# A change to a kernel

A Trainium2 kernel in raw Bass. Each change is traced through the code before it is run; then its result is given, and at the end why.

## The inputs

From the reference program:

~~~python
kernel_name = 'mk_recurrent_d2_jaxref_r8_03f8a8'
~~~

The reference program's inputs, by name, type and shape:

~~~text
L0_attn_x: float32 [8, 512, 128]
L0_attn_Wz: float32 [128, 128]
L0_attn_bz: float32 [128]
L0_attn_Wx: float32 [128, 128]
L0_attn_bx: float32 [128]
L0_attn_WB: float32 [128, 16]
L0_attn_bB: float32 [16]
L0_attn_WC: float32 [128, 16]
L0_attn_bC: float32 [16]
L0_attn_Wdt: float32 [128, 128]
L0_attn_bdt: float32 [128]
L0_attn_A_log: float32 [128, 16]
L0_attn_Wout: float32 [128, 128]
L0_attn_bout: float32 [128]
L0_ffn_router_w: float32 [8, 128]
L0_ffn_w1_w: float32 [8, 512, 128]
L0_ffn_w1_b: float32 [8, 512]
L0_ffn_w2_w: float32 [8, 128, 512]
L0_ffn_w2_b: float32 [8, 128]
L0_ffn_wg_w: float32 [8, 512, 128]
L0_ffn_wg_b: float32 [8, 512]
L1_attn_WQ: float32 [128, 128]
L1_attn_WK: float32 [128, 128]
L1_attn_WV: float32 [128, 128]
L1_ffn_w_ln1: float32 [128]
L1_ffn_Wq: float32 [128, 1024]
L1_ffn_Wkva: float32 [128, 48]
L1_ffn_Wkvb: float32 [16, 512]
L1_ffn_Wo: float32 [1024, 128]
L1_ffn_w_ln2: float32 [128]
L1_ffn_Wgate: float32 [128, 8]
L1_ffn_expert_bias: float32 [8]
L1_ffn_Wg: float32 [8, 128, 64]
L1_ffn_Wu: float32 [8, 128, 64]
L1_ffn_Wd: float32 [8, 64, 128]
L1_ffn_sWg: float32 [1, 128, 64]
L1_ffn_sWu: float32 [1, 128, 64]
L1_ffn_sWd: float32 [1, 64, 128]
~~~

## The kernel

This version passes the check below. Parts that the changes do not touch are left out, as marked.

~~~python
from contextlib import ExitStack
import numpy as np
import concourse.bass as bass
from concourse import mybir
ALU = mybir.AluOpType
ACT = mybir.ActivationFunctionType
AX = mybir.AxisListType.X
F32 = mybir.dt.float32
BF16 = mybir.dt.bfloat16
F32R = mybir.dt.float32r
U32 = mybir.dt.uint32
P = 128
B, L = 8, 512
J = L // P
# ... lines 15 to 30 left out
WEIGHTS = [
    ("ident", [P, P]), ("sel_bc", [96, 32]), ("mask", [P, P]), ("mask_t", [P, P]), ("cos", [P, L]), ("sin", [P, L]),
# ... lines 33 to 36 left out
    ("before", [P, P]), ("ones", [P, P]), ("steps", [P, T]), ("tiles", [P, NT]),
# ... lines 38 to 42 left out
SETUP_ONLY = {"sel_bc", "mask", "mask_t", "wq_nope_t", "wkvb_t", "wo_nope", "a_log", "bexp"}
# ... lines 44 to 47 left out
def two_layers(nc, x, w, out, xs, ys):
    with ExitStack() as ctx:
# ... lines 50 to 60 left out
        bank = [ctx.enter_context(nc.psum_tensor(f"bank{i}", [P, 2, L], F32)) for i in range(4)]
        def bk(i):
            return bank[i // 2][:, i % 2, :]
# ... lines 64 to 73 left out
        scan = scan_tiles(nc, ctx)
        sel_bc = sb("sel_bc16", [96, 32, P], BF16)
# ... lines 76 to 87 left out
        with ExitStack() as own:
# ... lines 89 to 93 left out
            with nc.Block() as block:
                @block.sync
                def _(sp):
# ... lines 97 to 105 left out
                def _(dve):
# ... lines 107 to 116 left out
                    nc.vector.tensor_copy(sel_bc[:], c["sel_bc"][:].unsqueeze(2).to_broadcast([96, 32, P]))
# ... lines 118 to 140 left out
                def _(act):
# ... lines 142 to 144 left out
                def _(pe):
# ... lines 146 to 183 left out
class Scan:
    def __init__(self, nc, t, c, bk, s):
        self.nc, self.t, self.c, self.bk, self.s = nc, t, c, bk, s
# ... lines 187 to 191 left out
        mm, v, s, c, bk = self.nc.tensor.matmul, self.v, self.s, self.c, self.bk
# ... lines 193 to 200 left out
    def spread(self, pe, n):
        mm, v, s, bk = self.nc.tensor.matmul, self.v, self.s, self.bk
# ... lines 203 to 208 left out
        mm(bk(6), self.t["sel_bc"][:, n, :], v["bc16"][:], start=True, stop=True)
        mm(bk(7), self.t["sel_bc"][:, NS + n, :], v["bc16"][:], start=True, stop=True).then_inc(s["sc_spread"], 1)
    def project_out(self, pe):
        mm, v, s = self.nc.tensor.matmul, self.v, self.s
# ... lines 213 to 251 left out
    def split_bc(self, dve):
        ve, v, s = self.nc.vector, self.v, self.s
        self.link = link = chain_of(dve, s["sc_dve_chain"])
        dve.wait_ge(s["sc_bc32"], 1)
        link(ve.tensor_tensor(v["r1"][:], v["bc32"][:], v["bc16"][:], ALU.subtract))
        ve.tensor_copy(v["bc16"][32:64, :], v["r1"][32:64, :])
        link(ve.tensor_copy(v["mid"][:], v["r1"][:]))
        link(ve.tensor_tensor(v["r2"][:], v["r1"][:], v["mid"][:], ALU.subtract))
        ve.tensor_copy(v["bc16"][64:96, :], v["r2"][64:96, :]).then_inc(s["sc_bc16"], 1)
# ... lines 261 to 290 left out
def route(nc, sems_of_stage, bk, c, x, xs, t):
    xn_t_all, eps = t["xn_t_all"], t["eps"]
    taken = []
    with ExitStack() as own:
# ... lines 295 to 321 left out
        scan = Scan(nc, t, c, bk, s)
        x_v = x.rearrange("b (j p) d -> b p j d", p=P)
        with nc.Block() as block:
            @block.sync
            def _(sp):
# ... lines 327 to 332 left out
                for name, _ in WEIGHTS:
# ... lines 334 to 338 left out
            def _(pe):
# ... lines 340 to 364 left out
            def _(act):
# ... lines 366 to 381 left out
            def _(pool):
# ... lines 383 to 396 left out
            def _(dve):
# ... lines 398 to 456 left out
                scan.split_bc(dve)
# ... lines 458 to 463 left out
def experts0(nc, sems_of_stage, bk, c, xs, ys, t):
    wexp, bias16, ones16, expert_of = c["wexp"], t["bias16"], t["ones16"], t["expert_of"]
    taken = []
    with ExitStack() as own:
# ... lines 468 to 477 left out
        with nc.Fori(0, PASSES) as b:
            with nc.Block() as block:
                @block.sync
                def _(sp):
# ... lines 482 to 491 left out
                def _(pe):
# ... lines 493 to 540 left out
                def _(act):
# ... lines 542 to 563 left out
                def _(dve):
# ... lines 565 to 602 left out
def layer1(nc, sems_of_stage, bk, bank, c, x, ys, out, t):
    vaug, wvo = t["vaug"], t["wvo"]
    taken = []
    with ExitStack() as own:
# ... lines 607 to 672 left out
        scan = Scan(nc, t, c, bk, s)
# ... lines 674 to 680 left out
        def gather(pool, batch):
            nc.gpsimd.tensor_copy(slot_now[:], t["slot2"][:, :, bass.ds(batch * J, J)])
            nc.gpsimd.tensor_copy(gate_now[:], t["gate2"][:, :, bass.ds(batch * J, J)]).then_inc(s["slot_copied"], 1)
            pool.wait_ge(s["slot_copied"], 1)
            for j in range(J):
                for k in range(2):
                    nc.gpsimd.indirect_dma_start(
                        out=expert_out[:, k, j, :], out_offset=None, in_=ys,
                        in_offset=bass.IndirectOffsetOnAxis(ap=slot_now[:, k, j:j + 1], axis=0)).then_inc(rows_gathered, 16)
# ... lines 690 to 705 left out
            link(v.tensor_tensor(grow0, t["scan"]["rows"][:], grow0, ALU.mult))
# ... lines 707 to 711 left out
            for j in range(J):
                last = v.bn_aggr(mv[:, j, :], stats[:, j, :])
            last.then_inc(s["var_ready"], 1)
        def inverse_roots(pool, link):
            g_ = nc.gpsimd
            pool.wait_ge(s["var_ready"], 1)
            link(g_.tensor_scalar(spread2[:], mv[:, :, 1], EPS, None, ALU.add))
            g_.tensor_tensor(rstd[:], spread2[:], t["minus_half"][:], ALU.pow).then_inc(s["rstd_ready"], 1)
            pool.wait_ge(s["rstd_ready"], 1)
            link(g_.tensor_tensor(spread2[:], rstd[:], rstd[:], ALU.mult))
            link(g_.tensor_tensor(spread2[:], spread2[:], mv[:, :, 1], ALU.mult))
            link(g_.tensor_scalar(spread2[:], spread2[:], EPS, None, ALU.add))
            g_.tensor_tensor(rrms[:], spread2[:], t["minus_half"][:], ALU.pow).then_inc(s["rrms_ready"], 1)
        def norm_rows(dve):
            v = nc.vector
            dve.wait_ge(s["rstd_ready"], 1)
            for j in range(J):
                last = v.tensor_scalar(xn[:, j, :], xt_next[:, j, :], mv[:, j, 0:1], rstd[:, j:j + 1], ALU.subtract, ALU.mult)
            last.then_inc(s["xn_ready"], 1)
            dve.wait_ge(s["xn_ready"], 1)
            dve.wait_ge(s["rrms_ready"], 1)
            v.tensor_tensor(xr[:], xn[:], rrms[:].unsqueeze(2).to_broadcast([P, J, P]), ALU.mult).then_inc(s["xr_ready"], 1)
        def rows_to_t(o_, rows, sem):
            for j in range(J):
                last = nc.tensor.transpose(bk(o_)[:, j * P:(j + 1) * P], rows[:, j, :], c["ident"][:])
            last.then_inc(s[sem], 1)
        def turn_norms(pe):
            pe.wait_ge(s["xn_ready"], 1)
            rows_to_t(7, xn, "xnt_psum")
            pe.wait_ge(s["xr_ready"], 1)
            rows_to_t(6, xr, "xrt_psum")
        def take_norms(act):
            act.wait_ge(s["xnt_psum"], 1)
            nc.scalar.activation(xn_t[:], bk(7), ACT.Copy)
            act.wait_ge(s["xrt_psum"], 1)
            nc.scalar.activation(xr_t[:], bk(6), ACT.Copy, scale=c["ln1"][:])
        with nc.Block() as block:
            @block.sync
            def _(sp):
                fetch_x(0)
            @block.gpsimd
            def _(pool):
                gather(pool, 0)
                inverse_roots(pool, chain_of(pool, s["pool_chain"]))
            @block.vector
            def _(dve):
                link = chain_of(dve, s["dve_chain"])
                combine(dve, link, 16 * 2 * J)
                end_layer0(dve, link)
                norm_rows(dve)
            @block.tensor
            def _(pe):
                turn_norms(pe)
            @block.scalar
            def _(act):
                silu0(act)
                take_norms(act)
        nc.all_engine_barrier(sems_to_clear=span(taken))
        with nc.Fori(0, B) as b:
            with nc.Block() as block:
                @block.sync
                def _(sp):
                    sp.wait_ge(s["xt_ready"], 1)
                    fetch_x(b + 1)
                    def maximum_rows(p):
                        sp.wait_ge(s["nmt_ready"], p + 1)
                        sp.wait_ge(s["low_ready"], p + 1)
                        for parity in range(2):
                            row = 64 * parity + KD - 1
                            sp.dma_start(q_stack[row:row + 1, p % 4, parity, :].bitcast(F32),
                                         neg_max_t[parity:parity + 1, p % 2, :].bitcast(F32)).then_inc(row_in[p], 16)
                    maximum_rows(0)
                    for p in range(HP):
                        if p + 1 < HP:
                            maximum_rows(p + 1)
                    sp.wait_ge(s["out_ready"], 1)
                    sp.dma_start(out[bass.ds(b, 1)].rearrange("o (j p) d -> (o p) j d", p=P), macc[:]).then_inc(s["stored"], 16)
                    sp.wait_ge(s["stored"], 16)
                @block.tensor
                def _(pe):
# ... lines 792 to 797 stand in the diff
                        last = mm(bk(4)[:, j * P:(j + 1) * P], xn_t[:, j * P:(j + 1) * P], c["wv1"][:], start=True, stop=True)
                    last.then_inc(s["qkv_psum"], 1)
                    mm(bk(0), c["wk"][:], xr_t[:], start=True, stop=True)
                    mm(bk(1), c["wk_swap"][:], xr_t[:], start=True, stop=True).then_inc(s["kproj_psum"], 1)
                    for j in range(J):
                        last = mm(bk(5)[:, j * LAT:(j + 1) * LAT], xr_t[:, j * P:(j + 1) * P], c["wlat"][:], start=True, stop=True)
                    last.then_inc(s["lat_psum"], 1)
                    scan.project(pe, "dt")
                    scan.project(pe, "bc")
                    def query(p):
                        if p <= 1:
                            pe.wait_ge(s["rope_used"], p + 1)
                        else:
                            pe.wait_ge(s["nmt_ready"], p - 1)
                        cols = slice(p * P, (p + 1) * P)
                        mm(bk(0), c["wq"][:, cols], xr_t[:], start=True, stop=True)
                        mm(bk(1), c["wq_swap"][:, cols], xr_t[:], start=True, stop=True).then_inc(s["q_psum"], 1)
                    def maxima(p, g):
                        if g == 0:
                            if p + 1 < HP:
                                pe.wait_ge(s["rope_used"], p + 3)
                            else:
                                pe.wait_ge(s["nmt_ready"], p)
                            if p == 0:
                                pe.wait_ge(s["kh_ready"], 1)
                            pe.wait_ge(s["high_ready"], p + 1)
                        for parity in range(2):
                            if g > 0:
                                pe.wait_ge(s["max_used"], 6 * p + 2 * g + parity - 1)
                            for i, at in groups[g]:
                                n = (i + 1) * P
                                rows = slice(64 * parity, 64 * parity + KD - 1)
                                dst = bank[0][:, parity, at:at + n]
                                mm(dst, q_stack[rows, p % 4, parity, i * P:(i + 1) * P], k_high[rows, 0:n], start=True, stop=False)
                                last = mm(dst[:, i * P:n], t["ident16"][:], t["mask16"][:], start=False, stop=True)
                            last.then_inc(s["max_psum"], 1)
                    def turn_maxima(p):
                        pe.wait_ge(s["max_used"], 6 * (p + 1))
                        for i in range(J):
                            last = tr(bk(0)[0:2, i * P:(i + 1) * P], neg_max[:, p % 2, i, :], ident[:])
                        last.then_inc(s["nmt_psum"], 1)
                    def scores(n):
                        p, kg = divmod(n, KG)
                        if kg == 0:
                            pe.wait_ge(row_in[p], 32)
                        if n == 0:
                            pe.wait_ge(s["k_ready"], 1)
                            pe.wait_ge(s["pt_ready"], J)
                        else:
                            pe.wait_ge(s["p_ready"], n)
                        for kt, at in key_groups[kg]:
                            for parity in range(2):
                                dst = bank[1][:, parity, at:at + L - kt * P]
                                query_t = q_stack[:, p % 4, parity, kt * P:L]
                                mm(dst, k_high[:, kt * P:(kt + 1) * P], query_t, start=True, stop=False)
                                mm(dst, k_low[:, kt * P:(kt + 1) * P], query_t, start=False, stop=False)
                                last = mm(dst[:, 0:P], t["ident16"][:], t["mask_t16"][:], start=False, stop=True)
                        last.then_inc(s["st_psum"], 1)
                    def weigh(n, parity):
                        p, kg = divmod(n, KG)
                        g = p // 2
                        if parity == 0:
                            pe.wait_ge(s["p_ready"], n + 1)
                            if n == 2 * KG:
                                pe.wait_ge(s["s1_ready"], 1)
                            elif n % (2 * KG) == 0 and g >= 2:
                                pe.wait_ge(s["yn_ready"], g - 1)
                        slot = 32 * (2 * (p % 2) + parity)
                        for kt, at in key_groups[kg]:
                            last = mm(quad_bank(g)[slot:slot + 32, kt * P:L], vaug[:, kt, :],
                                      probs[:, n % 3, parity, at:at + L - kt * P], start=(kt == 0), stop=(kg == KG - 1))
                        if parity == 1:
                            last.then_inc(s["av_done"], 1)
                    def denominators(g):
                        pe.wait_ge(s["o_ready"], g + 1)
                        for j in range(J):
                            last = mm(quad_bank(g)[:, 4 * j:4 * j + 4], o[:, g, j * P:(j + 1) * P], c["sel_den"][:],
                                      start=True, stop=True)
                        last.then_inc(s["den_psum"], 1)
                    def spread_reciprocals(g):
                        pe.wait_ge(s["wide_ready"], g + 1)
                        for j in range(J):
                            last = tr(quad_bank(g)[:, j * P:(j + 1) * P], rec_wide[:, j, :], ident[:])
                        last.then_inc(s["rec_psum"], 1)
                    query(0)
                    pe.wait_ge(s["qk_ready"], 2)
                    for i in range(J):
                        if i == 2:
                            pe.wait_ge(s["v_ready"], 1)
                        if i == 3:
                            pe.wait_ge(s["vaug_ready"], 1)
                        mm(bk(2 + i)[:, 0:(i + 1) * P], q1[:, i * P:(i + 1) * P], k1[:, 0:(i + 1) * P], start=True, stop=False)
                        mm(bk(2 + i)[:, i * P:(i + 1) * P], t["ident16"][:], t["mask16"][:], start=False,
                           stop=True).then_inc(s["s1_psum"], 1)
                    query(1)
                    maxima(0, 0)
                    scan.project(pe, "z")
                    maxima(0, 1)
                    maxima(0, 2)
                    turn_maxima(0)
                    query(2)
                    pe.wait_ge(s["p1_ready"], J)
                    for k in range(J):
                        for i in range(k, J):
                            last = tr(bk(2 + k)[:, i * P:(i + 1) * P], p1[:, i, k * P:(k + 1) * P], ident[:])
                        last.then_inc(s["pt_psum"], 1)
                    maxima(1, 0)
                    scan.project(pe, "x")
                    pe.wait_ge(s["pt_ready"], J)
                    for i in range(J):
                        for k in range(i + 1):
                            last = mm(bk(4)[:, i * P:(i + 1) * P], p1_t[:, k, i * P:(i + 1) * P], v1[:, k, :],
                                      start=(k == 0), stop=(k == i))
                    last.then_inc(s["av1_psum"], 1)
                    for p in range(HP):
                        first = KG * p
                        scores(first)
                        scan.spread(pe, 2 * p)
                        if p + 1 < HP:
                            maxima(p + 1, 1)
                        if p >= 1:
                            weigh(first - 1, 0)
                            weigh(first - 1, 1)
                        scores(first + 1)
                        if p + 1 < HP:
                            maxima(p + 1, 2)
                        weigh(first, 0)
                        if p + 1 < HP:
                            turn_maxima(p + 1)
                        weigh(first, 1)
                        scores(first + 2)
                        if p + 3 < HP:
                            query(p + 3)
                        if p % 2 == 0 and p >= 2:
                            denominators(p // 2 - 1)
                        scan.spread(pe, 2 * p + 1)
                        weigh(first + 1, 0)
                        weigh(first + 1, 1)
                        if p + 2 < HP:
                            maxima(p + 2, 0)
                        if p % 2 == 1 and p >= 3:
                            spread_reciprocals((p - 3) // 2)
                    weigh(KG * HP - 1, 0)
                    weigh(KG * HP - 1, 1)
                    denominators(3)
                    for g in range(4):
                        if g == 3:
                            spread_reciprocals(3)
                        pe.wait_ge(s["yn_ready"], g + 1)
                        if g == 0:
                            pe.wait_ge(s["p_ready"], KG * HP)
                        for j in range(J):
# ... lines 950 to 955 stand in the diff
                    for j in range(J):
                        last = mm(bk(5)[:, j * E:(j + 1) * E], xm_t[:, j * P:(j + 1) * P], c["router1"][:], start=True, stop=True)
                    last.then_inc(s["logits_ready"], 1)
                    def up(n):
                        if n >= 3:
                            pe.wait_ge(s["hm1_ready"], n - 2)
                        a_ = 2 * (n % 3)
                        cols = slice(n * P, (n + 1) * P)
                        mm(bk(a_), c["wg1"][:, cols], xm_t[:], start=True, stop=True).then_inc(s["g1_psum"], 1)
                        if n == 2:
                            pe.wait_ge(s["logits_used"], 1)
                        mm(bk(a_ + 1), c["wu1"][:, cols], xm_t[:], start=True, stop=True).then_inc(s["u1_psum"], 1)
                    for n in range(MT + 1):
                        up(n)
                    pe.wait_ge(s["hm1_ready"], 3)
                    pe.wait_ge(s["gates_ready"], 1)
                    for j in range(J):
                        last = tr(bk(4)[0:E, j * P:(j + 1) * P], gates[:, j, :], ident[:])
                    last.then_inc(s["gates_psum"], 1)
                    pe.wait_ge(s["hm1_ready"], MT + 1)
                    pe.wait_ge(s["gates_t_ready"], 1)
                    for n in range(MT):
                        mm(bk(n), c["sel_comb"][:, n * P:(n + 1) * P], gates_t[:], start=True, stop=True).then_inc(s["comb_psum"], 1)
                    pe.wait_ge(s["sc_done"], 1)
                    turn_norms(pe)
                    pe.wait_ge(s["hm_ready"], MT)
                    for j in range(J):
                        for n in range(MT + 1):
# ... lines 984 to 989 stand in the diff
                    act.wait_ge(s["qkv_psum"], 1)
                    af(q1[:], bk(2), ACT.Copy).then_inc(s["qk_ready"], 1)
                    af(k1[:], bk(3), ACT.Copy).then_inc(s["qk_ready"], 1)
                    scan.take_bc(act)
                    act.wait_ge(s["kk_ready"], 1)
                    af(k_high[:], kk[:], ACT.Copy).then_inc(s["kh_ready"], 1)
                    def high_parts(p):
                        act.wait_ge(s["q_ready"], p + 1)
                        if p >= 4:
                            act.wait_ge(s["st_psum"], KG * (p - 3))
                        for parity in range(2):
                            rows = slice(64 * parity, 64 * parity + 64)
                            last = af(q_stack[rows, p % 4, parity, :], q[rows, p % 2, :], ACT.Copy)
                        last.then_inc(s["high_ready"], 1)
                    def take_maxima(p):
                        act.wait_ge(s["nmt_psum"], p + 1)
                        if p >= 2:
                            act.wait_ge(row_in[p - 2], 32)
                        af(neg_max_t[:, p % 2, :], bk(0)[0:2, :], ACT.Copy).then_inc(s["nmt_ready"], 1)
                    def take_quad(g):
                        act.wait_ge(s["av_done"], 2 * KG * (g + 1))
                        af(o[:, g, :], quad_bank(g), ACT.Copy).then_inc(s["o_ready"], 1)
                    def exponentials(n):
                        act.wait_ge(s["st_psum"], n + 1)
                        if n >= 3:
                            act.wait_ge(s["av_done"], n - 2)
                        width = sum(L - kt * P for kt, _ in key_groups[n % KG])
                        af(probs[:, n % 3, :, 0:width], bank[1][:, :, 0:width], ACT.Exp, scale=0.125).then_inc(s["p_ready"], 1)
                    high_parts(0)
                    act.wait_ge(s["max1_ready"], 1)
                    for i in range(J):
                        af(p1[:, i, 0:(i + 1) * P], bk(2 + i)[:, 0:(i + 1) * P], ACT.Exp, bias=neg_max1[:, i:i + 1],
                           scale=float(P) ** -0.5, accum_out=den1[:, i:i + 1]).then_inc(s["p1_ready"], 1)
                    high_parts(1)
                    take_maxima(0)
                    scan.take_dt(act)
                    for k in range(J):
                        act.wait_ge(s["pt_psum"], k + 1)
                        af(p1_t[:, k, k * P:L], bk(2 + k)[:, k * P:L], ACT.Copy).then_inc(s["pt_ready"], 1)
                    scan.logarithm(act)
                    for n in range(3):
                        scan.decay(act, n)
                    for p in range(HP):
                        exponentials(KG * p)
                        if p + 2 < HP:
                            high_parts(p + 2)
                        exponentials(KG * p + 1)
                        if p + 1 < HP:
                            take_maxima(p + 1)
                        if p % 2 == 0 and p >= 2:
                            take_quad(p // 2 - 1)
                        if 2 * p + 3 < NS:
                            scan.decay(act, 2 * p + 3)
                        exponentials(KG * p + 2)
                        if 2 * p + 4 < NS:
                            scan.decay(act, 2 * p + 4)
                    take_quad(3)
                    act.wait_ge(s["x2_ready"], 1)
                    for j in range(J):
                        last = af(grow[:, j, :], x2[:, j, :], ACT.Square, accum_out=ssq[:, j:j + 1])
                    last.then_inc(s["ssq_ready"], 1)
                    act.wait_ge(s["xmt_psum"], 1)
                    af(xm_t[:], bk(4), ACT.Copy, scale=c["ln2"][:]).then_inc(s["xmt_ready"], 1)
                    act.wait_ge(s["shifted"], 1)
                    af(prob[:], prob[:], ACT.Exp).then_inc(s["exp_ready"], 1)
                    silu0(act)
                    for n in range(MT + 1):
                        act.wait_ge(s["g1_psum"], n + 1)
                        if n >= 2:
                            act.wait_ge(s["hm1_ready"], n - 1)
                        af(silu_g[n % 2], bk(2 * (n % 3)), ACT.Silu).then_inc(s["silu1_ready"], 1)
                    act.wait_ge(s["gates_psum"], 1)
                    af(gates_t[:], bk(4)[0:E, :], ACT.Copy).then_inc(s["gates_t_ready"], 1)
                    take_norms(act)
                    act.wait_ge(s["ssq_ready"], 1)
                    act.wait_ge(s["moe_ready"], 1)
                    af(grow[:], x2, ACT.Silu).then_inc(s["silu_ready"], 1)
                @block.gpsimd
                def _(pool):
                    link = chain_of(pool, s["pool_chain"])
# ... lines 1070 to 1076 stand in the diff
                            pool.wait_ge(s["low_ready"], p - 1)
                        g_.tensor_tensor(q[:, p % 2, :], qc[:, p % 2, :], qs[:, p % 2, :], ALU.add).then_inc(s["q_ready"], 1)
                    def widen(g):
                        pool.wait_ge(s["recip_ready"], g + 1)
                        if g >= 1:
# ... lines 1082 to 1089 stand in the diff
                            queries(p + 3)
                        if p % 2 == 0 and p >= 2:
                            widen(p // 2 - 1)
                        scan.add(pool, 2 * p + 1)
                    widen(3)
                    pool.wait_ge(s["ssq_ready"], 1)
                    link(g_.tensor_scalar(mean_sq[:], ssq[:], 1.0 / P, EPS, ALU.mult, ALU.add))
                    g_.tensor_tensor(rrms2[:], mean_sq[:], t["minus_half"][:], ALU.pow).then_inc(s["rrms2_ready"], 1)
                    inverse_roots(pool, link)
                @block.vector
                def _(dve):
                    link = chain_of(dve, s["dve_chain"])
                    v = nc.vector
                    dve.wait_ge(s["qkv_psum"], 2)
                    v.tensor_copy(flat(v1[:]), bk(4)).then_inc(s["v_ready"], 1)
                    dve.wait_ge(s["kproj_psum"], 1)
                    v.tensor_tensor(qc[:, 0, :], bk(0), c["cos"][:], ALU.mult)
                    v.scalar_tensor_tensor(qs[:, 0, :], bk(1), c["one_row"][:], c["sin"][:], ALU.add, ALU.mult).then_inc(s["rope_used"], 1)
                    dve.wait_ge(s["rope_used"], 1)
                    v.tensor_tensor(kk[:], qc[:, 0, :], qs[:, 0, :], ALU.add).then_inc(s["kk_ready"], 1)
                    dve.wait_ge(s["lat_psum"], 1)
                    v.tensor_copy(vaug[:, :, 0:LAT], bk(5)[:, 0:J * LAT].rearrange("p (j f) -> p j f", j=J)).then_inc(s["vaug_ready"], 1)
                    def rope(p):
                        dve.wait_ge(s["q_psum"], p + 1)
                        if p >= 2:
                            dve.wait_ge(s["q_ready"], p - 1)
                        v.tensor_tensor(qc[:, p % 2, :], bk(0), c["cos"][:], ALU.mult)
                        v.tensor_tensor(qs[:, p % 2, :], bk(1), c["sin"][:], ALU.mult).then_inc(s["rope_used"], 1)
                    def low_parts(p):
                        dve.wait_ge(s["high_ready"], p + 1)
                        for parity in range(2):
                            rows = slice(64 * parity, 64 * parity + 64)
                            other = slice(64 - 64 * parity, 128 - 64 * parity)
                            last = v.tensor_tensor(q_stack[other, p % 4, parity, :], q[rows, p % 2, :],
                                                   q_stack[rows, p % 4, parity, :].bitcast(F32), ALU.subtract)
                        last.then_inc(s["low_ready"], 1)
                    def reduce_maxima(p, g):
                        if p >= 2 and g == 0:
                            dve.wait_ge(s["nmt_psum"], p - 1)
                        for parity in range(2):
                            dve.wait_ge(s["max_psum"], 6 * p + 2 * g + parity + 1)
                            for i, at in groups[g]:
                                last = v.tensor_reduce(neg_max[:, p % 2, i, parity:parity + 1], bank[0][:, parity, at:at + (i + 1) * P],
                                                       AX, ALU.max, negate=True)
                            last.then_inc(s["max_used"], 1)
                    def reciprocals(g):
                        dve.wait_ge(s["den_psum"], g + 1)
                        if g >= 1:
                            dve.wait_ge(s["wide_ready"], g)
                        v.reciprocal(rec[:], quad_bank(g)[:, 0:4 * J].rearrange("p (j k) -> p j k", j=J)).then_inc(s["recip_ready"], 1)
                    def normalise(g):
                        dve.wait_ge(s["rec_psum"], g + 1)
                        v.tensor_tensor(o[:, g, :], o[:, g, :], quad_bank(g), ALU.mult).then_inc(s["yn_ready"], 1)
                    dve.wait_ge(s["kk_ready"], 1)
                    rope(0)
                    for i in range(J):
                        dve.wait_ge(s["s1_psum"], i + 1)
                        last = v.tensor_reduce(neg_max1[:, i:i + 1], bk(2 + i)[:, 0:(i + 1) * P], AX, ALU.max, negate=True)
# ... lines 1148 to 1159 stand in the diff
                    dve.wait_ge(s["p1_ready"], J)
                    link(v.reciprocal(rden1[:], den1[:]))
                    dve.wait_ge(s["av1_psum"], 1)
                    v.tensor_tensor(srow[:], bk(4).rearrange("p (j d) -> p j d", j=J),
                                    rden1[:].unsqueeze(2).to_broadcast([P, J, P]), ALU.mult).then_inc(s["s1_ready"], 1)
                    scan.make_u(dve)
                    for p in range(HP):
                        if p % 2 == 0 and p >= 4:
                            normalise(p // 2 - 2)
                        if p + 1 < HP:
                            reduce_maxima(p + 1, 1)
                            reduce_maxima(p + 1, 2)
                        scan.step(dve, 2 * p)
                        if p + 2 < HP:
                            low_parts(p + 2)
                        if p + 3 < HP:
                            rope(p + 3)
                        scan.step(dve, 2 * p + 1)
                        if p % 2 == 0 and p >= 2:
                            reciprocals(p // 2 - 1)
                        if p + 2 < HP:
                            reduce_maxima(p + 2, 0)
                    normalise(2)
                    reciprocals(3)
                    scan.gate(dve)
                    combine(dve, link, (b + 1) * (16 * 2 * J) + 16 * 2 * J)
                    normalise(3)
                    dve.wait_ge(s["att_psum"], 1)
                    for h in range(2):
                        last = v.tensor_tensor(x2[:, 2 * h:2 * h + 2, :], xn[:, 2 * h:2 * h + 2, :], bank[h][:, :, 0:P], ALU.add)
                    last.then_inc(s["x2_ready"], 1)
                    scan.finish(dve)
                    dve.wait_ge(s["x2_ready"], 1)
                    dve.wait_ge(s["rrms2_ready"], 1)
                    v.tensor_tensor(xm, x2, rrms2[:].unsqueeze(2).to_broadcast([P, J, P]), ALU.mult).then_inc(s["xm_ready"], 1)
                    dve.wait_ge(s["logits_ready"], 1)
                    v.tensor_tensor(prob[:], bk(5)[:, 0:J * E].rearrange("p (j e) -> p j e", j=J),
                                    c["bias1"][:].unsqueeze(1).to_broadcast([P, J, E]), ALU.add).then_inc(s["logits_used"], 1)
                    dve.wait_ge(s["logits_used"], 1)
                    top_two(v, dve, link, dict(prob=prob, small=small, rank=rank, gates=gates, cmp_a=cmp_a, cmp_b=cmp_b, c=c),
                            s, normalise=True)
                    for n in range(MT + 1):
                        dve.wait_ge(s["u1_psum"], n + 1)
                        dve.wait_ge(s["silu1_ready"], n + 1)
                        v.tensor_tensor(hm[n], bk(2 * (n % 3) + 1), silu_g[n % 2], ALU.mult).then_inc(s["hm1_ready"], 1)
                    end_layer0(dve, link)
                    for n in range(MT):
                        dve.wait_ge(s["comb_psum"], n + 1)
                        dve.wait_ge(s["hm1_ready"], n + 1)
                        v.tensor_tensor(hm[n], hm[n], bk(n), ALU.mult).then_inc(s["hm_ready"], 1)
                        if n == 1:
                            norm_rows(dve)
                    dve.wait_ge(s["moe_psum"], 1)
                    v.tensor_tensor(flat(x2), flat(x2), bk(5), ALU.add).then_inc(s["moe_ready"], 1)
                    dve.wait_ge(s["silu_ready"], 1)
                    link(v.tensor_tensor(macc[:], srow[:], grow[:], ALU.mult))
                    v.tensor_tensor(macc[:], macc[:], xt[:], ALU.add).then_inc(s["out_ready"], 1)
            nc.all_engine_barrier(sems_to_clear=span(taken))
def shape_tables():
    rows = np.arange(P)
    lane = rows % 64
    freq = (1.0 / np.float32(100000.0) ** (np.arange(0, ROPE, 2, dtype=np.float32) / np.float32(ROPE))).astype(np.float32)
    angle = np.outer(np.arange(L, dtype=np.float32), freq).astype(np.float32)
    cos, sin = np.zeros((P, L), np.float32), np.zeros((P, L), np.float32)
    for r in rows:
        if lane[r] < ROPE:
            cos[r] = np.cos(angle[:, lane[r] // 2])
            sin[r] = np.sin(angle[:, lane[r] // 2]) * (1 if lane[r] % 2 else -1)
        elif lane[r] < ROPE + LAT:
            cos[r] = 1.0
        elif lane[r] == KD - 1:
            sin[r] = 1.0
    one_row = (lane == KD - 1).astype(np.float32)[:, None]
    part = np.arange(96) % 32
    sel_bc = part[:, None] == np.arange(32)[None, :]
    lower = np.tile((np.arange(E)[None, :] < np.arange(E)[:, None]).reshape(1, E * E), (P, 1))
    sel_den = rows[:, None] == 32 * np.arange(4)[None, :] + LAT
    tile_col = np.arange(MT * P)
    sel_comb = np.arange(E)[:, None] == tile_col[None, :] // I1
    tables = {
        "ident": np.eye(P), "sel_bc": sel_bc, "mask": np.where(rows[None, :] > rows[:, None], MASKED, 0.0),
# ... lines 1241 to 1284 left out
def kernel(**inputs):
# ... lines 1286 to 1295 left out
    for name, _ in WEIGHTS:
# ... lines 1297 to 1304 left out
~~~

## The check

Each version is built for the chip and then run in the instruction-level simulator with its race detector on. The run must end, and the outputs must be finite and agree with the reference within bounds. A version can fail by a data race, a semaphore race, a deadlock, NaN or inf, wrong values, a read of memory that it has not written, or a refusal by the build. The simulator fills memory that was never written with NaN and refuses most reads of bytes that still belong to an earlier tile.

## Change 1, to the kernel above

~~~diff
--- before.py
+++ after.py
@@ -792,6 +792,9 @@
                     mm = nc.tensor.matmul
                     tr = nc.tensor.transpose
                     ident = c["ident"]
+                    def keep_warm(bank_no, n):
+                        for _ in range(n):
+                            mm(bk(bank_no), t["sel_bc"][:, 0, :], t["sel_bc"][:, 0:J, :].rearrange("p a b -> p (a b)"), start=True, stop=True)
                     mm(bk(2), c["wq1"][:], xn_t[:], start=True, stop=True)
                     mm(bk(3), c["wk1"][:], xn_t[:], start=True, stop=True).then_inc(s["qkv_psum"], 1)
                     for j in range(J):
@@ -950,6 +953,7 @@
                             last = mm(bk(j)[:, 0:P], o[:, g, j * P:(j + 1) * P], wvo[:, g, :], start=(g == 0), stop=(g == 3))
                     last.then_inc(s["att_psum"], 1)
                     scan.project_out(pe)
+                    keep_warm(7, 14)
                     pe.wait_ge(s["xm_ready"], 1)
                     rows_to_t(4, xm, "xmt_psum")
                     pe.wait_ge(s["xmt_ready"], 1)
@@ -984,6 +988,7 @@
                             last = mm(bk(5)[:, j * P:(j + 1) * P], hm[n][:, j * P:(j + 1) * P], c["wd1"][:, n * P:(n + 1) * P],
                                       start=(n == 0), stop=(n == MT))
                     last.then_inc(s["moe_psum"], 1)
+                    keep_warm(0, 20)
                 @block.scalar
                 def _(act):
                     af = nc.scalar.activation
@@ -1070,7 +1075,6 @@
                     g_ = nc.gpsimd
                     scan.copy_in(pool, b + 1)
                     g_.tensor_copy(xt[:], xt_next[:]).then_inc(s["xt_ready"], 1)
-                    gather(pool, b + 1)
                     def queries(p):
                         pool.wait_ge(s["rope_used"], p + 2)
                         if p >= 2:
@@ -1082,8 +1086,10 @@
                             pool.wait_ge(s["rec_psum"], g)
                         g_.tensor_copy(rec_wide[:].rearrange("p j (k r) -> p j k r", k=4),
                                        rec[:].unsqueeze(3).to_broadcast([P, J, 4, 32])).then_inc(s["wide_ready"], 1)
-                    for p in range(3):
-                        queries(p)
+                    queries(0)
+                    queries(1)
+                    gather(pool, b + 1)
+                    queries(2)
                     for p in range(HP):
                         scan.add(pool, 2 * p)
                         if p + 3 < HP:
@@ -1148,12 +1154,12 @@
                     link(last)
                     v.tensor_scalar(neg_max1[:], neg_max1[:], float(P) ** -0.5, None, ALU.mult).then_inc(s["max1_ready"], 1)
                     rope(1)
-                    scan.split_bc(dve)
                     dve.wait_ge(s["kh_ready"], 1)
                     v.tensor_tensor(k_low[:], kk[:], k_high[:].bitcast(F32), ALU.subtract).then_inc(s["k_ready"], 1)
                     for g in range(3):
                         reduce_maxima(0, g)
                     low_parts(0)
+                    scan.split_bc(dve)
                     rope(2)
                     low_parts(1)
                     reduce_maxima(1, 0)
~~~

### Trace

1. The hunks in order.
 - `keep_warm(bank_no, n)` is defined on PE: bf16 `t["sel_bc"]` operands, output `bk(bank_no)`.
 - `keep_warm(7, 14)` follows `scan.project_out(pe)`.
 - `keep_warm(0, 20)` follows the `moe_psum` increment.
 - On Pool, `gather(pool, b + 1)` moves from before `queries(0)` to between `queries(1)` and `queries(2)`.
 - On DVE, `scan.split_bc(dve)` moves from after `rope(1)` to after `low_parts(0)`.

2. Are the new operands legal? The stationary is `sel_bc[:, 0, :]`, [96, 128]. The moving is `sel_bc[:, 0:4, :]` merged to [96, 512], contiguous, on the same 96 partitions. The output is [128, 512] fp32, 2048 bytes, one bank. Setup writes `sel_bc` with `tensor_copy`, and `spread` already uses it as a stationary operand under that name in `t`. Each matmul has start and stop set, so nothing accumulates across them.

3. Does `keep_warm(7, 14)` overwrite a live bank 7? The last printed earlier writer is `scan.spread(pe, 15)`; its consumer is evidently `scan.step(dve, 15)`. PE then passes `pe.wait_ge(s["yn_ready"], 4)`, raised by `normalise(3)`, which DVE issues after every `step` and after `scan.gate`. The Trainium skill states that the VectorE queue is strict FIFO, so the step's reads precede that increment.

4. What of `project_out`'s result? Its body is left out, as is the body of `scan.finish`, so its bank is not printed. The attention output holds banks 0 to 3, `xm` is transposed into 4 and logits go into 5, which suggests 6 or 7. `pe.wait_ge(s["sc_done"], 1)` stands before `turn_norms`, which writes 7 and then 6, so it does not separate the two. If the result sits in 7, the warm-up would destroy it; in 6, nothing is touched. No printed line shows 7, so this stays an open risk and not a finding.

5. After the warm-up, the next printed writer of bank 7 is `rows_to_t(7, xn, "xnt_psum")`, also on PE. `take_norms` reads only after `xnt_psum`, and matmuls complete in program order. That pair is ordered.

6. Does `keep_warm(0, 20)` meet a reader of bank 0? The last reader is `v.tensor_tensor(hm[n], hm[n], bk(n), ALU.mult)` at n = 0. PE had waited `hm_ready >= MT` before the down matmuls. The concurrent DVE add reads `bk(5)`, a different bank. The next trip begins after `all_engine_barrier`. Bank 0 is free here.

7. Could the moved `gather` deadlock Pool? `queries(0)` waits `rope_used >= 2`, from the kproj step plus `rope(0)`. `queries(1)` waits 3, from `rope(1)`. Neither needs gathered rows. `gather` waits only `slot_copied >= 1`, which its own copy raises. `queries(2)` waits `rope_used >= 4` and `low_ready >= 1`; DVE reaches both without Pool beyond `q_ready >= 1`. The first printed consumer is `combine`, waiting on `(b + 1) * 128 + 128`: 256 at b = 0, 1152 at b = 7. Each trip still adds 8 × 16 = 128, so the counts are intact.

8. Does the later `split_bc` close a cycle? DVE now runs `k_low`, three `reduce_maxima(0, g)`, `low_parts(0)`, then `split_bc`. The reductions need `max_psum` up to 6, and PE's `maxima(0, 1)` comes after `scan.project(pe, "z")`. Would that projection wait on `sc_bc16`? Its body is left out. `split_bc` reads only SBUF tiles, and ACT's `take_bc` supplies `sc_bc32`, so the PSUM bank of bc is evidently released by ACT and not by this function.

9. For the rest of that path, `maxima(0, 0)` needs `rope_used >= 3`, `kh_ready` and `high_ready >= 1`, none from `split_bc`. `spread(0)`, the consumer of `bc16`, comes after `scores(0)`, long after `low_parts(0)`; DVE reaches `split_bc` without it. `self.link` is still set before `make_u` and `step`.

10. New DVE neighbours: `low_parts(0)` touches `q` and `q_stack`, while `split_bc` touches `r1`, `mid`, `r2`, `bc16`; `rope(2)` touches `qc` and `qs`. `k_low` keeps its `kh_ready` wait, and `kk_ready` was waited earlier. No dependent pair lost its semaphore.

11. Weighing: no printed line yields a fault. The riskiest access is the write of bank 7 after `project_out`; the `yn_ready` wait orders the spread readers, while the output bank of `project_out` remains unseen. The `project("z")` wait is the second unknown. A pass is expected.

Verdict before the run: it passes the check (chance of passing: 77 in 100).

### Result

The version passed the check.

## Why change 1 passed

A near version failed with a data race:

~~~text
PsumBankConflict: PSUM bank conflict (core 0): PE WRITE(bank3) and the earlier Activation READ(bank3) both use PSUM bank 7, partitions 0-31, and nothing orders them: the earlier instruction is Activation instruction #360 and engine PE is only synchronized with Activation instructions through #359.
Prior Instruction I-4323 : ACT Activation wait:S[l1_xnt_psum]>=1 out=[dt.float32@xn_t_set:[[512, 128], [1, 512]]] in=[dt.float32@bank3_set+512:[[1024, 128], [1, 512]], 0, 1, 0] func=ActivationFunctionType.Copy 
[cut]
~~~

From that version to this one:

~~~diff
--- before.py
+++ after.py
@@ -793,7 +793,7 @@
                     tr = nc.tensor.transpose
                     ident = c["ident"]
-                    def keep_warm(n):
+                    def keep_warm(bank_no, n):
                         for _ in range(n):
-                            mm(bk(7), t["sel_bc"][:, 0, :], t["sel_bc"][:, 0:J, :].rearrange("p a b -> p (a b)"), start=True, stop=True)
+                            mm(bk(bank_no), t["sel_bc"][:, 0, :], t["sel_bc"][:, 0:J, :].rearrange("p a b -> p (a b)"), start=True, stop=True)
                     mm(bk(2), c["wq1"][:], xn_t[:], start=True, stop=True)
                     mm(bk(3), c["wk1"][:], xn_t[:], start=True, stop=True).then_inc(s["qkv_psum"], 1)
@@ -954,5 +954,5 @@
                     last.then_inc(s["att_psum"], 1)
                     scan.project_out(pe)
-                    keep_warm(14)
+                    keep_warm(7, 14)
                     pe.wait_ge(s["xm_ready"], 1)
                     rows_to_t(4, xm, "xmt_psum")
@@ -989,5 +989,5 @@
                                       start=(n == 0), stop=(n == MT))
                     last.then_inc(s["moe_psum"], 1)
-                    keep_warm(20)
+                    keep_warm(0, 20)
                 @block.scalar
                 def _(act):
~~~

The easiest break was the second burst, `keep_warm(0, 20)`, placed after the `moe_psum` increment. The bank it overwrites must have no reader still running. Bank 0's last printed reader in the trip is DVE's `v.tensor_tensor(hm[n], hm[n], bk(n), ALU.mult).then_inc(s["hm_ready"], 1)` at n = 0, and PE passes `pe.wait_ge(s["hm_ready"], MT)` before the down matmuls, hence before the burst. The PSUM read that DVE makes after that loop is of `bk(5)`, another bank.

The near version ran both bursts on `bk(7)`. There `turn_norms` fills bank 7 and ACT reads it in `nc.scalar.activation(xn_t[:], bk(7), ACT.Copy)`, with no increment. PE's remaining wait, `hm_ready`, comes from DVE, which before raising it waits for no ACT increment made at or after that copy, so nothing orders PE after that copy. The message names it: an Activation Copy to `xn_t_set` waiting on `l1_xnt_psum`, in conflict with a PE write of PSUM bank 7. The PE instruction's source is not shown, but it is the second burst: its bank is the only thing the repair changes in effect. The rule, from the message and the Trainium skill's PSUM page, is that two engines' accesses to one bank and quadrant must be ordered.

`keep_warm(7, 14)` kept bank 7 and ran without a report.

On a chip. No chip run of this version is shown, and a pass in the simulator leaves that open.

The trace in hindsight. The forecast was right. Step 6 decided it: `hm_ready` covers bank 0's reader and `bk(5)` is another bank. Step 7 is false in one clause: DVE does not reach `rope_used >= 4` with only `q_ready >= 1`. `rope(2)` needs `query(2)`, which waits `nmt_ready >= 1` from `take_maxima(0)`, and ACT issues that after `high_parts(1)`, which waits `q_ready >= 2`. `queries(1)` raises that count and still stands before `gather`, so its conclusion holds. Steps 4 and 8 rested on left-out lines: the bank of `project_out`, and the waits of `scan.project(pe, "z")`. Step 3 rested on a guess too, that `scan.step(dve, 15)` consumes bank 7. The pass settles these doubts for the checker: the 14 matmuls on bank 7 hurt nothing and no cycle closes. Step 5 named `take_norms` as bank 7's reader, but did not ask whether PE is ever ordered after that read, which is what made bank 7 wrong for the second burst.

To carry over. When filler matmuls are added to keep TensorE busy, find the last reader of the chosen PSUM bank on each other engine and the wait that puts PE after it, separately at every place where the filler is called.
